# A change to a kernel

A Trainium2 kernel in Tile. Each change is traced through the code before it is run; then its result is given, and at the end why.

## The inputs

The reference program's inputs, by name, type and shape:

~~~text
x: float32 [16, 128, 1024]
ctx_4096: float32 [16, 128, 1024]
L0_xattn_Wq: float32 [1024, 1024]
L0_xattn_bq: float32 [1024]
L0_xattn_Wk: float32 [1024, 256]
L0_xattn_bk: float32 [256]
L0_xattn_Wv: float32 [1024, 256]
L0_xattn_bv: float32 [256]
L0_xattn_Wo: float32 [1024, 1024]
L0_xattn_bo: float32 [1024]
L0_ffn_kernel: bool [1024, 1024]
L0_ffn_scale: float32 []
~~~

## The kernel

This version passes the check below.

~~~python
import math
from contextlib import ExitStack
import concourse.bass as bass
import concourse.tile as tile
from concourse import mybir
from concourse.masks import make_identity
from concourse._compat import with_exitstack
FP = mybir.dt.float32
FR = mybir.dt.float32r
U8 = mybir.dt.uint8
AF = mybir.ActivationFunctionType
ALU = mybir.AluOpType
AX = mybir.AxisListType
PSUM = bass.MemoryType.PSUM
P = 128
EPS = 1e-5
FRACTION_EXC = 0.8
class Stream:
    def __init__(self):
        self.queue, self.events, self.now, self.n = [], [], 0.0, 0
    def add(self, *gens):
        self.queue.extend(gens)
    def later(self, us, fn):
        self.n += 1
        self.events.append((self.now + us, self.n, fn))
    def fire(self):
        event = min(self.events)
        self.events.remove(event)
        self.now += event[2]() or 0.0
    def piece(self):
        while self.queue:
            try:
                self.now += next(self.queue[0])
                return True
            except StopIteration:
                self.queue.pop(0)
        return False
    def run(self, until, keep=lambda: False):
        while self.now < until or keep():
            while self.events and min(self.events)[0] <= self.now:
                self.fire()
            if not self.piece():
                if not self.events:
                    return
                self.fire()
    def drain(self):
        while self.queue or self.events:
            self.run(self.now + 1.0)
def mixed(dense, light, skip=0, every=1):
    for n, us in enumerate(dense):
        yield us
        if n >= skip and (n - skip) % every == 0:
            yield next(light, 0.0)
    yield from light
def once(fn, *args):
    fn(*args)
    yield 0.0
@with_exitstack
def kernel_body(
    ctx: ExitStack,
    tc: tile.TileContext,
    x: bass.AP,
    key_value: bass.AP,
    Wq: bass.AP,
    bq: bass.AP,
    Wk: bass.AP,
    bk: bass.AP,
    Wv: bass.AP,
    bv: bass.AP,
    Wo: bass.AP,
    bo: bass.AP,
    ffn_w: bass.AP,
    ffn_scale: bass.AP,
    out: bass.AP,
):
    nc = tc.nc
    B, S, D = x.shape
    KV = Wk.shape[1]
    F = ffn_w.shape[1]
    HD = 32
    NG = D // KV
    NI = P // HD
    NA = KV // P
    NC = D // P
    XB = 3
    GB = 2
    T = GB * S
    HALF = 512
    assert S == P and F == D and NG == NI and NC == NA * NG
    n_exc = round(D * FRACTION_EXC)
    w_inh = -FRACTION_EXC / (1.0 - FRACTION_EXC)
    scale = 1.0 / math.sqrt(HD)
    const = ctx.enter_context(tc.tile_pool(name="const", bufs=1))
    dram = ctx.enter_context(tc.tile_pool(name="dram", bufs=1, space=bass.MemoryType.DRAM))
    work = ctx.enter_context(tc.tile_pool(name="work", bufs=1))
    small = ctx.enter_context(tc.tile_pool(name="small", bufs=4))
    ps_mm = ctx.enter_context(tc.tile_pool(name="ps_mm", bufs=2, space=PSUM))
    ps_tp = ctx.enter_context(tc.tile_pool(name="ps_tp", bufs=2, space=PSUM))
    ps_sc = ctx.enter_context(tc.tile_pool(name="ps_sc", bufs=4, space=PSUM))
    ident = const.tile([P, P], FP, name="ident")
    make_identity(nc, ident)
    minus_half = const.tile([P, 1], FP, name="minus_half")
    nc.gpsimd.memset(minus_half, -0.5)
    wk_sb = const.tile([P, NC, KV], FP, name="wk_sb")
    wv_sb = const.tile([P, NC, KV], FP, name="wv_sb")
    wf_sb = const.tile([P, NC, F], FR, name="wf_sb")
    bqT = const.tile([P, NA, NG], FP, name="bqT")
    bkT = const.tile([P, NA], FP, name="bkT")
    bv_b = const.tile([P, KV], FP, name="bv_b")
    bo_b = const.tile([P, D], FP, name="bo_b")
    fscale = const.tile([P, 1], FP, name="fscale")
    xs, xns, cs = {}, {}, {}
    NB = P // 32
    def load_ctx(b):
        c_t = work.tile([P, NB, NC, 32], FP, tag="ctx", name=f"ctx{b}", bufs=2)
        src = key_value[b].rearrange("(t r) (k c f) -> k r t (c f)", r=32, k=NB, c=NC)
        for k in range(NB):
            dst = c_t[k * 32 : (k + 1) * 32].rearrange("r t c f -> r t (c f)")
            nc.sync.dma_start(out=dst, in_=src[k])
        cs[b] = c_t
    def load_by_quadrants(dst, w):
        src = w.rearrange("(k c f) n -> k f c n", k=NB, f=32)
        for k in range(NB):
            nc.sync.dma_start(out=dst[k * 32 : (k + 1) * 32], in_=src[k])
    def load_x(b):
        x_t = work.tile([P, D], FP, tag="xn", name=f"xn{b}", bufs=3)
        nc.sync.dma_start(out=x_t, in_=x[b])
        xns[b] = x_t
    def load_residual(b, us=4.0):
        x_t = work.tile([P, D], FP, tag="x", name=f"x{b}", bufs=XB)
        nc.sync.dma_start(out=x_t, in_=x[b])
        xs[b] = x_t
        for k in range(4):
            cut = slice(k * D // 4, (k + 1) * D // 4)
            stream.later(
                4.0 + us * k,
                lambda cut=cut: nc.gpsimd.tensor_add(x_t[:, cut], x_t[:, cut], bo_b[:, cut]) and None,
            )
    load_ctx(0)
    load_by_quadrants(wv_sb, Wv)
    load_ctx(1)
    load_by_quadrants(wk_sb, Wk)
    load_x(0)
    load_x(1)
    nc.gpsimd.dma_start(out=bkT, in_=bk)
    nc.gpsimd.dma_start(out=bv_b, in_=bv.partition_broadcast(P))
    nc.gpsimd.dma_start(out=bqT, in_=bq.rearrange("p (a g) -> p a g", a=NA))
    nc.gpsimd.dma_start(out=fscale, in_=ffn_scale.partition_broadcast(P))
    nc.sync.dma_start(out=bo_b, in_=bo.partition_broadcast(P))
    bqs = const.tile([P, NA, NG], FP, name="bqs")
    PIECE = 1024
    RING = 8
    feed, pieces = [], []
    def want(src):
        feed.append(src)
        return len(feed) - 1
    def fetch():
        n = len(pieces)
        if n < len(feed):
            t = work.tile([P, PIECE], FP, tag="piece", name=f"piece{n}", bufs=RING)
            src = feed[n]()
            nc.sync.dma_start(out=t.rearrange("p (c n) -> p c n", c=src.shape[1]), in_=src)
            pieces.append(t)
    def q_block(r, o, k):
        src = Wq.rearrange("(r c p) n -> r p c n", r=2, p=P)[r]
        at = o * HALF + k * HALF // 2
        return src[:, :, at : at + HALF // 2]
    def o_block(r, o, k):
        src = Wo.rearrange("(r k c p) n -> r k p c n", r=2, k=2, p=P)[r, k]
        return src[:, :, o * HALF : (o + 1) * HALF]
    sums = {
        (w, n, k): dram.tile([P, PIECE], FP, name=f"{w}_{n}_{k}")
        for w in "qo"
        for n in range(1, 5)
        for k in range(2)
    }
    def want_sum(w, n, k):
        c = 4 if w == "q" else 2
        return want(lambda: sums[w, n, k].rearrange("p (c n) -> p c n", c=c))
    raws = []
    def load_ffn():
        fw = ffn_w.rearrange("(c p) n -> p c n", p=P)
        for h in range(2):
            raw = work.tile([P, NC // 2, F], U8, tag="x", name=f"raw{h}", bufs=XB)
            nc.sync.dma_start(out=raw, in_=fw[:, h * NC // 2 : (h + 1) * NC // 2])
            raws.append(raw)
    def convert_ffn():
        row_w = const.tile([P, 1], FP, name="row_w")
        nc.gpsimd.memset(row_w, 1.0)
        nc.gpsimd.affine_select(
            out=row_w,
            in_=row_w,
            compare_op=ALU.is_ge,
            fill=w_inh,
            base=n_exc % P - 1,
            pattern=[[0, 1]],
            channel_multiplier=-1,
        )
        def chunk_(c):
            raw = raws[c // (NC // 2)][:, c % (NC // 2)]
            if (c + 1) * P <= n_exc:
                nc.scalar.copy(wf_sb[:, c], raw)
            else:
                w = w_inh if c * P >= n_exc else row_w
                nc.scalar.activation(wf_sb[:, c], raw, AF.Copy, scale=w)
        for c in range(NC):
            stream.later(2.0 * c, lambda c=c: chunk_(c))
    def half_stats(stats, src, k):
        nc.vector.bn_stats(stats[:, k], src[:, k * HALF : (k + 1) * HALF])
    def normalize(dst, src, stats, name):
        mv = small.tile([P, 2], FP, tag="mv", name=f"mv_{name}")
        nc.vector.bn_aggr(mv, stats)
        ve = small.tile([P, 1], FP, tag="ve", name=f"ve_{name}")
        nc.vector.tensor_scalar_add(ve, mv[:, 1:2], EPS)
        rstd = small.tile([P, 1], FP, tag="rstd", name=f"rs_{name}")
        nc.gpsimd.tensor_tensor(rstd, ve, minus_half, ALU.pow)
        nc.vector.tensor_scalar(dst, src, mv[:, 0:1], rstd, ALU.subtract, ALU.mult)
    def new_stats(name):
        return small.tile([P, D // HALF, 6], FP, tag="stats", name=f"st_{name}")
    def accumulate(mm, pairs):
        n = len(pairs)
        for k, (lhsT, rhs) in enumerate(pairs):
            nc.tensor.matmul(mm, lhsT=lhsT, rhs=rhs, start=k == 0, stop=k == n - 1)
            if k % 2 == 1 and k < n - 1:
                yield 2 * rhs.shape[-1] / 600
    cTs, xTs, kTs, vs, qTs = {}, {}, {}, {}, {}
    HC = NC // 2
    def turned(store, srcs, grp, h, name, batches=range(GB)):
        if (grp, h) not in store:
            store[grp, h] = work.tile([P, HC, T], FP, tag="tT", name=f"{name}T{grp}_{h}", bufs=3)
        for j in batches:
            b = grp * GB + j
            src = srcs.pop(b) if h == 1 else srcs[b]
            tp = ps_tp.tile([P, HC, P], FP, tag="tp", name=f"tp_{name}{b}_{h}")
            for c in range(HC):
                at = (h * HC + c) * P
                nc.tensor.transpose(tp[:, c], src[:, at : at + P], ident)
            nc.scalar.copy(store[grp, h][:, :, j * S : (j + 1) * S], tp)
            yield 0.45
    def turn_ctx(b, h):
        grp, j = b // GB, b % GB
        if (grp, h) not in cTs:
            cTs[grp, h] = work.tile([P, HC, T], FP, tag="tT", name=f"cT{grp}_{h}", bufs=3)
        src = cs.pop(b) if h == 1 else cs[b]
        nc.vector.transpose(
            cTs[grp, h][:, :, j * S : (j + 1) * S].rearrange("p c (t n) -> p t c n", t=NB),
            src[:, :, h * HC : (h + 1) * HC],
        )
    def prep_ctx(grp, *us):
        for n, at in enumerate(us):
            stream.later(at, lambda n=n: turn_ctx(grp * GB + n % GB, n // GB))
    def prep_x(grp, h):
        yield from turned(xTs, xns, grp, h, "x")
    def chunk(store, grp, c):
        return store[grp, c // HC][:, c % HC]
    def norm_x(b):
        stats = new_stats(f"a{b}")
        for k in range(D // HALF):
            half_stats(stats, xns[b], k)
        normalize(xns[b], xns[b], stats, f"a{b}")
    def prep_k(grp):
        kT = work.tile([P, NA, T], FP, tag="kT", name=f"kT{grp}", bufs=2)
        kTs[grp] = kT
        for a in range(NA):
            mm = ps_mm.tile([P, T], FP, tag="mm", name=f"k_{grp}_{a}")
            yield from accumulate(
                mm, [(wk_sb[:, c, a * P : (a + 1) * P], chunk(cTs, grp, c)) for c in range(NC)]
            )
            nc.scalar.activation(kT[:, a], mm, AF.Identity, bias=bkT[:, a : a + 1])
            yield 0.85
    def prep_v(grp, batches=range(GB)):
        for j in batches:
            b = grp * GB + j
            v = work.tile([P, KV], FP, tag="v", name=f"v{b}", bufs=4)
            mm = ps_mm.tile([P, KV], FP, tag="mm", name=f"v_{b}")
            yield from accumulate(
                mm, [(chunk(cTs, grp, c)[:, j * S : (j + 1) * S], wv_sb[:, c]) for c in range(NC)]
            )
            nc.vector.tensor_add(v, mm, bv_b)
            vs[b] = v
            yield 0.85
    S4 = [P, NG, S]
    ADD, SUB, MULT = ALU.add, ALU.subtract, ALU.mult
    def prep_q_plain(a, at):
        for j in range(GB):
            qTs[j, a] = work.tile(S4, FP, tag="qT", name=f"qT{j}_{a}", bufs=6)
        for g in range(NG):
            mm = ps_mm.tile([P, GB, S], FP, tag="mm", name=f"q_{a}_{g}")
            k, cols = g // 2, slice(g % 2 * P, (g % 2 + 1) * P)
            yield from accumulate(
                mm,
                [
                    (
                        pieces[at[c // HC, k]].rearrange("p (c n) -> p c n", c=HC)[:, c % HC, cols],
                        chunk(xTs, 0, c),
                    )
                    for c in range(NC)
                ],
            )
            nc.scalar.activation(
                qTs[0, a][:, g], mm[:, 0], AF.Identity, bias=bqs[:, a, g : g + 1], scale=scale
            )
            nc.vector.tensor_scalar(
                qTs[1, a][:, g], mm[:, 1], scale, bqs[:, a, g : g + 1], MULT, ADD
            )
            yield 0.85
    def product(mm, pairs, start):
        for n, (part, some) in enumerate(pairs):
            for k, (lhsT, rhs) in enumerate(some):
                nc.tensor.matmul(
                    mm if part is None else mm[:, part],
                    lhsT=lhsT,
                    rhs=rhs,
                    start=start and n == k == 0,
                    stop=k == len(some) - 1,
                    skip_group_check=True,
                )
                if k % 2 == 1:
                    yield 2 * rhs.shape[-1] / 600
    def seven(name, product_of, read):
        u = ps_mm.tile([P, HALF], FP, tag="mm", name=f"{name}_u")
        yield from product_of("a11 b11", u, True)
        read(u, "c11")
        mm = ps_mm.tile([P, HALF], FP, tag="mm", name=f"{name}_c")
        yield from product_of("a12 b21", mm, True)
        read(mm, "c11")
        yield from product_of("s2 t2", u, False)
        read(u, "c12")
        mm = ps_mm.tile([P, HALF], FP, tag="mm", name=f"{name}_v")
        yield from product_of("s1 t1", mm, True)
        read(mm, "c22")
        yield from product_of("s3 t3", u, False)
        read(u, "c22")
        yield from product_of("s4 b22", mm, False)
        read(mm, "c12")
        yield from product_of("a22 t4", u, False)
        read(u, "c21")
    PRODUCTS = ["a11 b11", "a12 b21", "s2 t2", "s1 t1", "s3 t3", "s4 b22", "a22 t4"]
    def prep_q(grp):
        blocks = {"a11": (0, 0), "a12": (1, 0), "a22": (1, 1)}
        ids = {}
        for prod in PRODUCTS:
            left = prod.split()[0]
            for k in range(2):
                if left in blocks:
                    r, o = blocks[left]
                    ids[prod, k] = want(lambda r=r, o=o, k=k: q_block(r, o, k))
                else:
                    ids[prod, k] = want_sum("q", int(left[1]), k)
        def run():
            half = {}
            for h in range(2):
                for j in range(GB):
                    half[f"b{h + 1}{j + 1}"] = xTs[grp, h][:, :, j * S : (j + 1) * S]
            t = {n: work.tile(S4, FP, tag="comb", name=f"t{n}_{grp}", bufs=4) for n in range(1, 5)}
            def sum_(n, left, right):
                right = t[right] if right in t else half[right]
                nc.vector.tensor_tensor(t[n], half[left], right, SUB)
                half[f"t{n}"] = t[n]
            for us, *args in (
                (1.0, 1, "b12", "b11"),
                (2.5, 2, "b22", 1),
                (7.0, 3, "b22", "b12"),
                (9.5, 4, "b21", 2),
            ):
                stream.later(us, lambda args=args: sum_(*args))
            b0 = grp * GB
            out = {
                f"c{o + 1}{j + 1}": work.tile(S4, FP, tag="qT", name=f"qT{b0 + j}_{o}", bufs=6)
                for o in range(NA)
                for j in range(GB)
            }
            for o in range(NA):
                for j in range(GB):
                    qTs[b0 + j, o] = out[f"c{o + 1}{j + 1}"]
            written = set()
            def product_of(prod, mm, start):
                rhs = half[prod.split()[1]]
                mm = mm.rearrange("p (g n) -> p g n", g=NG)
                for k in range(2):
                    w = pieces[ids[prod, k]].rearrange("p (c n) -> p c n", c=HC)
                    yield from product(
                        mm,
                        [
                            (
                                2 * k + g,
                                [(w[:, c, g * P : (g + 1) * P], rhs[:, c]) for c in range(HC)],
                            )
                            for g in range(2)
                        ],
                        start and k == 0,
                    )
                    fetch()
            def read(mm, c):
                mm = mm.rearrange("p (g n) -> p g n", g=NG)
                if c in written:
                    other = out[c]
                else:
                    other = bqs[:, int(c[1]) - 1].unsqueeze(2).to_broadcast(S4)
                written.add(c)
                nc.vector.scalar_tensor_tensor(out[c], mm, scale, other, MULT, ADD)
            yield from seven(f"q{grp}", product_of, read)
        return run()
    yTs = {}
    def scores(b, a):
        grp, cols = b // GB, slice(b % GB * S, (b % GB + 1) * S)
        qT, kT = qTs[b, a], kTs[grp]
        tiles = [ps_sc.tile([P, NG, S], FP, tag="sc", name=f"sc_{b}_{a}_{i}") for i in range(NI)]
        for g in range(NG):
            for i in range(NI):
                rows = slice(i * HD, (i + 1) * HD)
                nc.tensor.matmul(
                    tiles[i][:, g],
                    lhsT=qT[rows, g],
                    rhs=kT[rows, a, cols],
                    start=True,
                    stop=True,
                )
        return tiles
    def exponentials(b, a, i, tile_):
        n = f"{b}_{a}_{i}"
        negm = small.tile([P, NG], FP, tag="negm", name=f"negm_{n}")
        nc.vector.tensor_reduce(negm, tile_, AX.X, ALU.max, negate=True)
        p = work.tile([P, NG, S], FP, tag="p", name=f"p_{n}", bufs=4)
        total = small.tile([P, NG], FP, tag="total", name=f"total_{n}")
        for g in range(NG):
            nc.scalar.activation(
                p[:, g],
                tile_[:, g],
                AF.Exp,
                bias=negm[:, g : g + 1],
                accum_out=total[:, g : g + 1],
            )
        return p, total
    def divide(b, a, i, p, total):
        inv = small.tile([P, NG], FP, tag="inv", name=f"inv_{b}_{a}_{i}")
        nc.vector.reciprocal(inv, total)
        nc.vector.tensor_mul(p, p, inv.unsqueeze(2).to_broadcast([P, NG, S]))
    def turn(b, a, i, p):
        tp = ps_tp.tile([P, NG, S], FP, tag="tp", name=f"tpp_{b}_{a}_{i}")
        for g in range(NG):
            nc.tensor.transpose(tp[:, g], p[:, g], ident)
        pt = work.tile([P, NG, S], FP, tag="pt", name=f"pt_{b}_{a}_{i}", bufs=4)
        nc.scalar.copy(pt, tp)
        return pt
    def weighted(b, a, pts):
        mm = ps_tp.tile([P, NG, S], FP, tag="tp", name=f"av_{b}_{a}")
        for i in range(NI):
            h = a * NI + i
            nc.tensor.matmul(
                mm[i * HD : (i + 1) * HD],
                lhsT=vs[b][:, h * HD : (h + 1) * HD],
                rhs=pts[i],
                start=True,
                stop=True,
            )
        yTs[b, a] = work.tile(S4, FP, tag="yT", name=f"yT{b}_{a}", bufs=7)
        nc.scalar.copy(yTs[b, a], mm)
    x2Ts, x2ns, x2stats = {}, {}, {}
    def out_proj(grp):
        blocks = {"b11": (0, 0), "b21": (1, 0), "b22": (1, 1)}
        ids = {}
        for prod in PRODUCTS:
            right = prod.split()[1]
            for k in range(2):
                if right in blocks:
                    r, o = blocks[right]
                    ids[prod, k] = want(lambda r=r, o=o, k=k: o_block(r, o, k))
                else:
                    ids[prod, k] = want_sum("o", int(right[1]), k)
        def run():
            b0 = grp * GB
            half = {f"a{j + 1}{a + 1}": yTs.pop((b0 + j, a)) for j in range(GB) for a in range(NA)}
            s = {n: work.tile(S4, FP, tag="comb", name=f"s{n}_{grp}", bufs=4) for n in range(1, 5)}
            def sum_(n, left, right, op):
                left = s[left] if left in s else half[left]
                right = s[right] if right in s else half[right]
                nc.vector.tensor_tensor(s[n], left, right, op)
                half[f"s{n}"] = s[n]
            for us, *args in (
                (1.0, 1, "a22", "a21", ADD),
                (2.5, 2, 1, "a11", SUB),
                (7.0, 3, "a11", "a21", SUB),
                (9.5, 4, "a12", 2, SUB),
            ):
                stream.later(us, lambda args=args: sum_(*args))
            stats = [new_stats(f"f{b0 + j}") for j in range(GB)]
            reads = dict.fromkeys(["c11", "c12", "c21", "c22"], 0)
            def product_of(prod, mm, start):
                lhsT = half[prod.split()[0]]
                for k in range(2):
                    w = pieces[ids[prod, k]].rearrange("p (c n) -> p c n", c=2)
                    for c in range(2):
                        nc.tensor.matmul(
                            mm,
                            lhsT=lhsT[:, 2 * k + c],
                            rhs=w[:, c],
                            start=start and k == c == 0,
                            stop=k == c == 1,
                            skip_group_check=True,
                        )
                    fetch()
                    yield 2 * HALF / 600
            def read(mm, c):
                j, h = int(c[1]) - 1, int(c[2]) - 1
                x_t, cols = xs[b0 + j], slice(h * HALF, (h + 1) * HALF)
                nc.vector.tensor_add(x_t[:, cols], mm, x_t[:, cols])
                reads[c] += 1
                if reads[c] < (1 if c == "c21" else 2):
                    return
                stream.later(1.0, lambda: half_stats(stats[j], x_t, h) and None)
                if c in ("c12", "c21"):
                    x2n = work.tile([P, D], FP, tag="xn", name=f"x2n{b0 + j}", bufs=3)
                    x2ns[b0 + j] = x2n
                    us = 3.0 if c == "c12" else 4.5
                    stream.later(us, lambda: normalize(x2n, x_t, stats[j], f"f{b0 + j}"))
            yield from seven(f"o{grp}", product_of, read)
        return run()
    def ffn_transpose(b):
        hi = work.tile([P, NC, S], FR, tag="x2h", name=f"x2h{b}", bufs=2)
        lo = work.tile([P, NC, S], FR, tag="x2l", name=f"x2l{b}", bufs=2)
        src = x2ns.pop(b)
        x2Ts[b] = (lo, hi)
        for h in range(NC // 4):
            tp = ps_tp.tile([P, 4, P], FP, tag="tp", name=f"tp_f{b}_{h}")
            for j in range(4):
                c = 4 * h + j
                nc.tensor.transpose(tp[:, j], src[:, c * P : (c + 1) * P], ident)
            cut = slice(4 * h, 4 * h + 4)
            nc.scalar.copy(hi[:, cut], tp)
            nc.vector.tensor_tensor(lo[:, cut], tp, hi[:, cut], ALU.subtract)
            yield 0.45
    def ffn(b):
        parts, x_t = x2Ts.pop(b), xs.pop(b)
        for h in range(F // HALF):
            cut = slice(h * HALF, (h + 1) * HALF)
            mm = ps_mm.tile([P, HALF], FP, tag="mm", name=f"f_{b}_{h}")
            pairs = [(part[:, c], wf_sb[:, c, cut]) for c in range(NC) for part in parts]
            for us in accumulate(mm, pairs):
                yield us / 4
            nc.vector.scalar_tensor_tensor(
                x_t[:, cut], mm, fscale, x_t[:, cut], ALU.mult, ALU.add
            )
            if b == B - 1:
                nc.sync.dma_start(out=out[b][:, cut], in_=x_t[:, cut])
            yield 0.43
        if b < B - 1:
            nc.sync.dma_start(out=out[b], in_=x_t)
    def attend(b, a, length):
        tiles = scores(b, a)
        stream.now += 1.2
        pts = [None] * NI
        for i in range(NI):
            def first(i=i):
                p, total = exponentials(b, a, i, tiles[i])
                stream.later(2.3, lambda: divide(b, a, i, p, total))
                def third():
                    pts[i] = turn(b, a, i, p)
                    return 0.45
                stream.later(length / 2 - 3.0, third)
            stream.later(0.7 + 2.4 * i, first)
        return pts
    def combine(w, k, part):
        if w == "q":
            a11, a12, a21, a22 = [part[r, o] for o in range(2) for r in range(2)]
            ops = [(a22, a21, a22, ADD), (a21, a11, a21, SUB), (a11, a22, a11, SUB), (a12, a12, a11, SUB)]
            order = (a22, a11, a21, a12)
        else:
            b11, b12, b21, b22 = [part[r, o] for r in range(2) for o in range(2)]
            ops = [(b11, b12, b11, SUB), (b12, b22, b12, SUB), (b22, b22, b11, SUB), (b21, b21, b22, SUB)]
            order = (b11, b22, b12, b21)
        for dst, left, right, op in ops:
            for h in range(2):
                cols = slice(h * HALF, (h + 1) * HALF)
                nc.vector.tensor_tensor(dst[:, cols], left[:, cols], right[:, cols], op)
            yield
        for n, t in enumerate(order):
            nc.sync.dma_start(out=sums[w, n + 1, k], in_=t)
    def chain(*gens):
        for gen in gens:
            yield from gen
    def spread(gen, us, then=lambda: None):
        def step():
            if next(gen, "end") != "end":
                stream.later(us, step)
            else:
                then()
        stream.later(us, step)
    def load_o_part(k):
        part = {}
        for r in range(2):
            for o in range(2):
                tag = ("x2h", "x2l")[o]
                t = work.tile([P, PIECE], FP, tag=tag, name=f"wo{k}_{r}_{o}", bufs=2)
                nc.sync.dma_start(out=t.rearrange("p (c n) -> p c n", c=2), in_=o_block(r, o, k))
                part[r, o] = t
        return part
    BLOCKS = [(r, o) for r in range(2) for o in range(2)]
    NGRP = B // GB
    with tc.manual_schedule():
        stream = Stream()
        at_q = {}
        for k in range(2):
            for o in range(2):
                for r in range(2):
                    at_q[r, o, k] = want(lambda r=r, o=o, k=k: q_block(r, o, k))
        qs, os = {1: prep_q(1)}, {}
        for grp in range(NGRP):
            os[grp] = out_proj(grp)
            if grp + 2 < NGRP:
                qs[grp + 2] = prep_q(grp + 2)
        for _ in range(RING):
            fetch()
        o_parts = [load_o_part(0)]
        def plain(a):
            return prep_q_plain(a, {(r, k): at_q[r, a, k] for r in range(2) for k in range(2)})
        for j in range(GB):
            for h in range(2):
                turn_ctx(j, h)
            stream.add(prep_v(0, [j]))
        stream.add(prep_k(0))
        stream.run(0.0, lambda: len(stream.queue) > 1)
        nc.vector.tensor_scalar_mul(bqs, bqT, scale)
        for j in range(GB):
            norm_x(j)
        def sums_of_wo():
            def then():
                o_parts.append(load_o_part(1))
                for j in range(GB):
                    load_ctx(GB + j)
                for j in range(GB):
                    load_x(GB + j)
                load_ffn()
            stream.later(4.0, lambda: spread(combine("o", 0, o_parts[0]), 1.5, then))
        stream.add(prep_x(0, 0), prep_x(0, 1), once(sums_of_wo), plain(0))
        stream.run(0.0, lambda: stream.queue)
        def get_x(b, us):
            load_x(b)
            stream.later(us, lambda: norm_x(b))
        def get_ctx(grp):
            if grp < NGRP:
                for j in range(GB):
                    load_ctx(grp * GB + j)
        def residuals(grp):
            for j in range(GB):
                load_residual(grp * GB + j, 1.0 if grp == 0 else 4.0)
        def sums_of_wq(k):
            def then():
                for _ in range(4):
                    fetch()
                if k == 1:
                    spread(combine("o", 1, o_parts[1]), 2.5)
            spread(combine("q", k, {(r, o): pieces[at_q[r, o, k]] for r, o in BLOCKS}), 1.5, then)
        def between(gen, n, fn, *args):
            for i, us in enumerate(gen):
                yield us
                if i + 1 == n:
                    fn(*args)
        for grp in range(NGRP):
            b0, b1, nxt = grp * GB, grp * GB + 1, grp + 1
            p0, p1 = b0 - 2, b0 - 1
            first, more = grp == 0, nxt < NGRP
            last = grp == NGRP - 1
            length = 17.4 if first else 24.0 if grp < NGRP - 2 else 22.0
            if first:
                stream.add(
                    once(prep_ctx, nxt, 2.0, 5.0),
                    between(plain(1), 9, sums_of_wq, 0),
                    once(sums_of_wq, 1),
                    once(turn_ctx, nxt * GB, 1),
                    once(turn_ctx, nxt * GB + 1, 1),
                    once(norm_x, nxt * GB),
                    prep_k(nxt),
                    once(get_ctx, nxt + 1),
                    once(norm_x, nxt * GB + 1),
                    prep_v(nxt),
                    prep_x(nxt, 0),
                    prep_x(nxt, 1),
                    once(convert_ffn),
                    between(qs[nxt], 40, residuals, grp),
                )
            elif more:
                stream.add(
                    once(get_x, nxt * GB, 14.0),
                    once(prep_ctx, nxt, 3.7, 8.0, 13.0, 18.0),
                    os[grp - 1],
                    once(get_ctx, nxt + 1),
                    prep_k(nxt),
                    mixed(prep_v(nxt), chain(ffn_transpose(p0), ffn_transpose(p1)), 1, 2),
                    once(get_x, nxt * GB + 1, 5.0),
                )
                if nxt < NGRP - 1:
                    stream.add(ffn(p0), mixed(ffn(p1), prep_x(nxt, 0), 12))
                else:
                    stream.add(mixed(ffn(p0), prep_x(nxt, 0), 14))
                stream.add(once(residuals, grp), prep_x(nxt, 1), qs[nxt])
            else:
                stream.add(
                    os[grp - 1],
                    mixed(ffn(p1 - 2), ffn_transpose(p0), 10, 2),
                    once(load_residual, b0, 2.0),
                    mixed(ffn(p0), ffn_transpose(p1), 8, 2),
                    once(load_residual, b1, 2.0),
                )
            if not more:
                for q in range(2 * NA):
                    b, a = grp * GB + q % GB, q // GB
                    start = stream.now
                    pts = attend(b, a, 15.0)
                    stream.later(15.0, lambda b=b, a=a, pts=pts: weighted(b, a, pts) or 1.0)
                    stream.run(start + 12.0)
                stream.drain()
                break
            for q in range(2 * NA):
                b, a = grp * GB + q % GB, q // GB
                start = stream.now
                pts = attend(b, a, length)
                if q == 2 * NA - 1:
                    stream.run(start + length - 2.0, lambda: stream.queue)
                else:
                    stream.run(start + length - 2.0)
                stream.run(stream.now, lambda: None in pts)
                weighted(b, a, pts)
                stream.now += 1.0
        stream.add(
            os[NGRP - 1],
            mixed(ffn(B - 3), ffn_transpose(B - 2), 10, 2),
            mixed(ffn(B - 2), ffn_transpose(B - 1), 8, 2),
            ffn(B - 1),
        )
        stream.drain()
_INS = [
    "x",
    "ctx_4096",
    "L0_xattn_Wq",
    "L0_xattn_bq",
    "L0_xattn_Wk",
    "L0_xattn_bk",
    "L0_xattn_Wv",
    "L0_xattn_bv",
    "L0_xattn_Wo",
    "L0_xattn_bo",
    "L0_ffn_kernel",
    "L0_ffn_scale",
]
_OUTS = [((16, 128, 1024), "float32")]
def kernel(**inputs):
    import numpy as _np
    import concourse.bacc as _bacc
    import concourse.tile as _tile
    from concourse import mybir as _mybir
    from concourse.bass_utils import run_bass_kernel_spmd as _run
    nc = _bacc.Bacc("TRN2", target_bir_lowering=False, num_devices=1)
    arrays, args = {}, []
    for name in _INS:
        a = _np.ascontiguousarray(inputs[name])
        if name == "L0_xattn_Wq":
            a = _np.ascontiguousarray(a.reshape(1024, 2, 4, 4, 32).transpose(0, 1, 3, 2, 4)).reshape(1024, 1024)
        elif name == "L0_xattn_bq":
            a = _np.ascontiguousarray(a.reshape(2, 4, 4, 32).transpose(1, 3, 0, 2)).reshape(128, 8)
        elif name == "L0_xattn_bk":
            a = _np.ascontiguousarray(a.reshape(2, 128).transpose(1, 0))
        elif name == "L0_xattn_Wo":
            a = _np.ascontiguousarray(a.reshape(2, 4, 4, 32, 1024).transpose(0, 2, 1, 3, 4)).reshape(1024, 1024)
        arrays[f"in_{name}_dram"] = a
        args.append(nc.dram_tensor(f"in_{name}_dram", a.shape, _mybir.dt.from_np(a.dtype), kind="ExternalInput").ap())
    for i, (shape, dtype) in enumerate(_OUTS):
        dt = _mybir.dt.from_np(_np.dtype(dtype))
        args.append(nc.dram_tensor(f"out_{i}_dram", shape, dt, kind="ExternalOutput").ap())
    with _tile.TileContext(nc) as tc:
        kernel_body(tc, *args)
    r = _run(nc, [arrays], core_ids=[0])
    got = tuple(r.results[0][f"out_{i}_dram"] for i in range(len(_OUTS)))
    return got[0]
~~~

## The check

Each version is built for the chip and then run in the instruction-level simulator with its race detector on. The run must end, and the outputs must be finite and agree with the reference within bounds. A version can fail by a data race, a semaphore race, a deadlock, NaN or inf, wrong values, a read of memory that it has not written, or a refusal by the build. The simulator fills memory that was never written with NaN and refuses most reads of bytes that still belong to an earlier tile. Tile gives a tile its slot at its first write; tiles of one tag take their slots in the order in which the code first writes them, while other ready work may be reordered; a deadlock over slots is found when the kernel is built.

## Change 1, to the kernel above

~~~diff
--- before.py
+++ after.py
@@ -205,6 +205,26 @@
                 nc.scalar.activation(wf_sb[:, c], raw, AF.Copy, scale=w)
         for c in range(NC):
             stream.later(2.0 * c, lambda c=c: chunk_(c))
+    def through_dram(row, name, then):
+        there = dram.tile([P, NB, D // NB], FP, name=f"dram_{name}")
+        nc.sync.dma_start(out=there.rearrange("p k n -> p (k n)"), in_=row)
+        def back():
+            c_t = work.tile([P, NB, NC, 32], FP, tag="xn", name=f"turn_{name}", bufs=3)
+            src = there.rearrange("(t r) k n -> k r t n", r=32)
+            for k in range(NB):
+                dst = c_t[k * 32 : (k + 1) * 32].rearrange("r t c f -> r t (c f)")
+                nc.sync.dma_start(out=dst, in_=src[k])
+            stream.later(5.0, lambda: then(c_t))
+        stream.later(3.5, back)
+    def normalize_to_dram(src, stats, name, then):
+        row = work.tile([P, D], FP, tag="xn", name=f"row_{name}", bufs=3)
+        normalize(
+            row.rearrange("p (k c f) -> p c k f", k=NB, c=NC),
+            src.rearrange("p (c k f) -> p c k f", k=NB, c=NC),
+            stats,
+            name,
+        )
+        through_dram(row, name, then)
     def half_stats(stats, src, k):
         nc.vector.bn_stats(stats[:, k], src[:, k * HALF : (k + 1) * HALF])
     def normalize(dst, src, stats, name):
@@ -253,6 +273,21 @@
         yield from turned(xTs, xns, grp, h, "x")
     def chunk(store, grp, c):
         return store[grp, c // HC][:, c % HC]
+    def turn_x(b):
+        grp, j = b // GB, b % GB
+        x_t, stats = xns.pop(b), new_stats(f"a{b}")
+        for k in range(D // HALF):
+            half_stats(stats, x_t, k)
+        def turn(c_t, h=0):
+            if (grp, h) not in xTs:
+                xTs[grp, h] = work.tile([P, HC, T], FP, tag="tT", name=f"xT{grp}_{h}", bufs=3)
+            nc.vector.transpose(
+                xTs[grp, h][:, :, j * S : (j + 1) * S].rearrange("p c (t n) -> p t c n", t=NB),
+                c_t[:, :, h * HC : (h + 1) * HC],
+            )
+            if h == 0:
+                stream.later(1.5, lambda: turn(c_t, 1))
+        normalize_to_dram(x_t, stats, f"x{b}", turn)
     def norm_x(b):
         stats = new_stats(f"a{b}")
         for k in range(D // HALF):
@@ -509,27 +544,50 @@
                 if reads[c] < (1 if c == "c21" else 2):
                     return
                 stream.later(1.0, lambda: half_stats(stats[j], x_t, h) and None)
-                if c in ("c12", "c21"):
+                if c in ("c12", "c21") and b0 + j < B - 2 * GB:
+                    us = 3.0 if c == "c12" else 4.5
+                    b = b0 + j
+                    stream.later(
+                        us,
+                        lambda: normalize_to_dram(
+                            x_t, stats[j], f"f{b}", lambda c_t: ffn_split(b, c_t)
+                        ),
+                    )
+                elif c in ("c12", "c21"):
                     x2n = work.tile([P, D], FP, tag="xn", name=f"x2n{b0 + j}", bufs=3)
                     x2ns[b0 + j] = x2n
                     us = 3.0 if c == "c12" else 4.5
                     stream.later(us, lambda: normalize(x2n, x_t, stats[j], f"f{b0 + j}"))
             yield from seven(f"o{grp}", product_of, read)
         return run()
-    def ffn_transpose(b):
+    def new_parts(b):
         hi = work.tile([P, NC, S], FR, tag="x2h", name=f"x2h{b}", bufs=2)
         lo = work.tile([P, NC, S], FR, tag="x2l", name=f"x2l{b}", bufs=2)
+        x2Ts[b] = (lo, hi)
+    def split(b, h, tp):
+        lo, hi = (part[:, 4 * h : 4 * h + 4] for part in x2Ts[b])
+        nc.scalar.copy(hi, tp)
+        nc.vector.tensor_tensor(lo, tp, hi, ALU.subtract)
+    def ffn_transpose(b):
+        new_parts(b)
         src = x2ns.pop(b)
-        x2Ts[b] = (lo, hi)
         for h in range(NC // 4):
             tp = ps_tp.tile([P, 4, P], FP, tag="tp", name=f"tp_f{b}_{h}")
             for j in range(4):
                 c = 4 * h + j
                 nc.tensor.transpose(tp[:, j], src[:, c * P : (c + 1) * P], ident)
-            cut = slice(4 * h, 4 * h + 4)
-            nc.scalar.copy(hi[:, cut], tp)
-            nc.vector.tensor_tensor(lo[:, cut], tp, hi[:, cut], ALU.subtract)
+            split(b, h, tp)
             yield 0.45
+    def ffn_split(b, c_t, h=0):
+        if h == 0:
+            new_parts(b)
+        tp = ps_tp.tile([P, 4, P], FP, tag="tp", name=f"tp_f{b}_{h}")
+        nc.vector.transpose(
+            tp.rearrange("p c (t n) -> p t c n", t=NB), c_t[:, :, 4 * h : 4 * h + 4]
+        )
+        split(b, h, tp)
+        if h == 0:
+            stream.later(1.7, lambda: ffn_split(b, c_t, 1))
     def ffn(b):
         parts, x_t = x2Ts.pop(b), xs.pop(b)
         for h in range(F // HALF):
@@ -634,9 +692,9 @@
             stream.later(4.0, lambda: spread(combine("o", 0, o_parts[0]), 1.5, then))
         stream.add(prep_x(0, 0), prep_x(0, 1), once(sums_of_wo), plain(0))
         stream.run(0.0, lambda: stream.queue)
-        def get_x(b, us):
+        def get_x(b, us, then=norm_x):
             load_x(b)
-            stream.later(us, lambda: norm_x(b))
+            stream.later(us, lambda: then(b))
         def get_ctx(grp):
             if grp < NGRP:
                 for j in range(GB):
@@ -661,7 +719,7 @@
             p0, p1 = b0 - 2, b0 - 1
             first, more = grp == 0, nxt < NGRP
             last = grp == NGRP - 1
-            length = 17.4 if first else 24.0 if grp < NGRP - 2 else 22.0
+            length = 17.4 if first else 23.0 if grp < NGRP - 2 else 21.6
             if first:
                 stream.add(
                     once(prep_ctx, nxt, 2.0, 5.0),
@@ -679,21 +737,33 @@
                     once(convert_ffn),
                     between(qs[nxt], 40, residuals, grp),
                 )
+            elif nxt < NGRP - 1:
+                stream.add(
+                    once(prep_ctx, nxt, 3.7, 8.0, 13.0, 18.0),
+                    os[grp - 1],
+                    once(get_ctx, nxt + 1),
+                    once(get_x, nxt * GB, 6.0, turn_x),
+                    prep_k(nxt),
+                    once(get_x, nxt * GB + 1, 6.0, turn_x),
+                    prep_v(nxt),
+                    ffn(p0),
+                    ffn(p1),
+                    once(residuals, grp),
+                    qs[nxt],
+                )
             elif more:
                 stream.add(
                     once(get_x, nxt * GB, 14.0),
                     once(prep_ctx, nxt, 3.7, 8.0, 13.0, 18.0),
                     os[grp - 1],
-                    once(get_ctx, nxt + 1),
                     prep_k(nxt),
-                    mixed(prep_v(nxt), chain(ffn_transpose(p0), ffn_transpose(p1)), 1, 2),
+                    prep_v(nxt),
                     once(get_x, nxt * GB + 1, 5.0),
+                    mixed(ffn(p0), prep_x(nxt, 0), 14),
+                    once(residuals, grp),
+                    prep_x(nxt, 1),
+                    qs[nxt],
                 )
-                if nxt < NGRP - 1:
-                    stream.add(ffn(p0), mixed(ffn(p1), prep_x(nxt, 0), 12))
-                else:
-                    stream.add(mixed(ffn(p0), prep_x(nxt, 0), 14))
-                stream.add(once(residuals, grp), prep_x(nxt, 1), qs[nxt])
             else:
                 stream.add(
                     os[grp - 1],
~~~

### Trace

1. Hunks in order.
 - `through_dram` and `normalize_to_dram` are new. They add a DRAM tile `there` [128, 4, 256] and SBUF tiles `row` and `c_t` (4 KiB per partition each). Both SBUF tiles use tag `"xn"`, which has 3 slots.
 - `turn_x` is new. It reads an `xn` tile, goes through DRAM and transposes on VectorE into `xT` (tag `"tT"`).
 - `out_proj.read` takes the DRAM path when b < 12.
 - `ffn_transpose` is split into `new_parts`, `split` and `ffn_split`. The last writes PSUM tag `"tp"` from VectorE.
 - `get_x` gains `then`, and `length` becomes 23.0 or 21.6.
 - Groups 1 to 5 get a new stream list. Group 6 loses `get_ctx` and its transposes.

2. Is the layout right? `row[k,c,f]` holds feature c*128+k*32+f. `src = there.rearrange("(t r) k n -> k r t n", r=32)` gives src[k] as [32, 4, 256], the shape of `dst`. So c_t[32k+r, t, c, f] holds token 32t+r and feature 128c+32k+f. The 32×32 block transpose puts that value at partition 32k+f, column 32t+r, which is feature 128c+p. `q_block` splits rows as `(r c p)`, so it matches. The layout closes as correct.

3. Are the operands legal? `ffn_split` writes fp32 from VectorE into PSUM. The Trainium skill's PSUM page allows 4-byte VectorE writes there. `tp` [128, 4, 128] fp32 is 2048 bytes, one bank. `tensor_tensor(lo, tp, hi, ...)` has one PSUM input. The DMAs place partitions through dim 0 (`c_t[k*32:(k+1)*32]`). No illegal operand is seen.

4. Is `x2Ts[b]` set before `ffn(b)` pops it? Let R be the stream time at which `out_proj` ends. The c12 normalize fires at about R, `back` at R+4.3, `ffn_split` h=0 near R+9.4 to 9.9, and h=1 near R+11.6. `prep_k` and `prep_v` take 16 pieces of about 0.853, or 13.65, so `ffn(p0)` starts later. For p1 the split runs from about R+14.4 to R+17, while `ffn(p0)` takes another 6.8. Both parts exist in time. In group 6, b=10 and 11 follow the same path, and `ffn(11)` runs in group 7.

5. Group 6 drops `get_ctx(nxt + 1)`, which is `get_ctx(8)`. The guard `grp < NGRP` made that a no-op. Nothing is lost.

6. The `"xn"` tag has 3 slots and up to five kinds of tenant. Are there ever four live tiles? Take group 1. Query 0 starts at S0, and scoring adds 1.2. Four `third` events add 1.8. `out_proj` needs 14 pieces of 1.707, and 11 of them run before S0+21 is passed. After `weighted` and the next `attend`, the last three end at S1+6.3, which is R.

7. Allocations by stream time after R:
 - 0: `row_f0`, whose reader DMA is issued at once; then the load of xn4.
 - 4.3: `turn_f0`.
 - 5.1: `row_f1`, which takes `row_f0`'s slot.
 - 6.4: `row_x4` from `turn_x(4)`. xn4 has its last reader here.
 - 7.7: the load of xn5, after `prep_k`. Its `turn_x` is due at 13.7.
 - 9.4 to 9.9: `turn_f1`, whose `then` is due no sooner than 14.4.
 - 10.7: `turn_x4`, from `stream.later(3.5, back)`.

 At 10.7 the live tiles are `turn_f0` (h=1 due about 11.1), xn5 and `turn_f1`. So `turn_x4` is a fourth tenant.

8. Does that first excess lock up? The first write of `turn_x4` is a DMA on the sync queue. The release of `turn_f0` is a VectorE transpose coming slightly later in code. Between the two, nothing on VectorE waits for a later sync DMA: `turn_f0` is already loaded and the intervening matmuls use resident weights. On separate queues this is a wait, not a cycle.

9. The next allocation is `row_x5`, from `turn_x(5)` at R+13.7 or just after. Who holds the slots?
 - xn5: its last reader is `normalize(row, src, ...)`, the very instruction that must write `row_x5`.
 - `turn_f1`: its readers are the two `nc.vector.transpose` calls of `ffn_split`, due no sooner than R+14.4 and R+16.
 - `turn_x4`: its readers are the `turn` transposes, due from about R+15.7 and R+17.2.

 All three slots are held, and every releasing instruction is either this normalize or a VectorE instruction later in the code.

10. Does event jitter remove this? `turn_f1` cannot be free before 4.5+3.5+5.0+1.7 = R+14.7. `turn_x(5)` is due at 6.83+6.0 = R+12.83 plus whatever non-piece time falls in `prep_k`. In group 1 that is two `third` steps, 0.9. The query ends at S1+21, about R+14.7, so its 2.2 jump comes too late to postpone `turn_x(5)`. The order holds for group 1.

11. What does the order on VectorE imply? The code sits in `tc.manual_schedule()`, and the Stream emits instructions in the order wanted. The Trainium skill's PSUM page states that the VectorE queue is strict FIFO. If emitted order is kept per engine, the normalize into `row_x5` waits for a slot, the transposes that free one stand behind it on VectorE, and the cycle is closed. If the scheduler lifts ready transposes over the blocked normalize, the slot comes free. How far `manual_schedule` permits that is not printed.

12. Does the old order avoid such a cycle? There xn4, x2n0 and x2n1 filled the three slots, and `once(get_x, nxt * GB + 1, 5.0)` stood after both `ffn_transpose` generators had read theirs. No `"xn"` tile there needed a release emitted later. The new list loses that property.

13. Remaining places. `"x2h"` and `"x2l"` hold two batches, and in groups 2 to 6 each earlier pair is consumed by `ffn` of the previous group. `"tT"` is written in event order. DRAM bytes are written by one DMA and read through a tracked tile. No race or value fault is visible.

14. Ranking: layout, operands and missing-key suspicions closed. The slot cycle of step 9 is met first, in group 1, while the kernel is being built. It rests on VectorE keeping emitted order under the manual schedule, which is likely though not printed. The forecast is a deadlock over the `"xn"` slots.

Verdict before the run: it deadlocks (chance of passing: 33 in 100).

### Result

The version deadlocked.

~~~text
DeadlockException: Deadlock detected!
Tile row_x5_1516 (needed by I-1523, InstTensorScalarPtr from kernel.py::237) is waiting for a slot of tag 'xn' of pool 'work' (bufs=3); all of that tag's slots are held by turn_f1_1468, turn_x4_1488, xn5_1460.
If the tiles on a line above must be live at the same time, raise bufs= for their tag or give some of them another tag.
  line 840, in kernel: with _tile.TileContext(nc) as tc:
~~~

## Trying a fix

Step 9 names this cycle: normalize must write `row_x5_1516` at I-1523 while reading `xn5_1460`, and `turn_f1_1468` and `turn_x4_1488` hold the other two of `bufs=3`. Rows need another home; tag `"x"` has a third slot idle until `residuals`, so no SBUF is added.

~~~diff
--- before.py
+++ after.py
@@ -218,5 +218,5 @@
         stream.later(3.5, back)
     def normalize_to_dram(src, stats, name, then):
-        row = work.tile([P, D], FP, tag="xn", name=f"row_{name}", bufs=3)
+        row = work.tile([P, D], FP, tag="x", name=f"row_{name}", bufs=XB)
         normalize(
             row.rearrange("p (k c f) -> p c k f", k=NB, c=NC),
~~~

Each row leaves by a DMA emitted directly after its normalize, so one spare `"x"` slot beside the two residual tiles serves all rows; `residuals` follows later. With `xn5` released, `turn_x5` then finds the third `"xn"` slot. `turn_x4` still waits for `turn_f0`, which the failing build already survived. The remaining risk is what the deadlock hid: tag `"tT"` with three slots, or VectorE transposes into PSUM. Chance of passing: 80 in 100.

The patched version passed the check.

The run confirms that the cycle over `"xn"` is gone and that the `"tT"` and PSUM risks did not materialise in the simulator; the patched version was not run on a chip. The patch cures the fault and keeps the whole change. It gives up the spare `"x"` slot, which every row now shares with the residual tiles. `turn_x4` still waits for the last transpose of `turn_f0`, which is emitted after it; that is a wait across engines and no cycle.

## Why change 1 failed

The deciding rule comes from the message plus this code: a tile's first write needs a slot whose release is not that write itself and does not lie behind it, on its engine or through its data. Here `xn5` is released by the very normalize that writes `row_x5`, and the transposes that release `turn_f1` and `turn_x4` stand behind that normalize on VectorE. In the kernel before the change, `norm_x` normalized in place, and the second `get_x` stood after both `ffn_transpose` generators, so no such release lay ahead.

On a chip. The build stops while the instructions are being ordered, so no program exists and nothing reaches a chip.

The trace in hindsight. The forecast of a deadlock was right, and step 9 decided it. Step 8 holds as well: the build got past the earlier excess, since `turn_x4` appears in the message as a holder, not as the waiter. The patched version leaves that excess in place and passes.

The recounts in steps 4 and 10 that fix the order hold: 16 pieces of 0.853 give 13.65, and 4.5+3.5+5.0+1.7 gives 14.7.

Step 11 left open whether `manual_schedule` keeps VectorE's emitted order; the deadlock shows that no later transpose was lifted over the blocked normalize here. The 33 for passing came from that doubt, which was fair to state.

To carry over. When a change adds tenants to a slot tag under a manual schedule, list the holders at each new tile's first write and check that at least one is released by an instruction that is not that write itself and does not stand behind it, on its engine or through its data; an in-place step turned into source plus destination needs a slot besides its source's.
